# Expert phase rewritten from rolled hardware loops to a uniform unrolled round schedule with four drain rounds

A Trainium2 kernel in raw Bass, reviewed for correctness before it was run.

## The reference

~~~python
import numpy as np
import jax
import jax.numpy as jnp
def _softmax(x, axis=-1):
    return jax.nn.softmax(x, axis=axis)
def _gelu(x):
    return jax.nn.gelu(x, approximate=True)
def _silu(x):
    return jax.nn.silu(x)
def _sigmoid(x):
    return jax.nn.sigmoid(x)
def _layernorm(x, axis=-1, eps=1e-05):
    m = jnp.mean(x, axis=axis, keepdims=True)
    v = jnp.var(x, axis=axis, keepdims=True)
    return (x - m) / jnp.sqrt(v + eps)
def _scatter_add(tgt, idx, src, axis=0):
    return tgt.at[idx].add(src)
def _segment_sum(src, seg, n):
    return jax.ops.segment_sum(src, seg, n)
kernel_name = 'mk_seq_postln_d1_jaxref_r8_15ba76'
def setup_inputs(seed: int=0):
    np.random.seed(seed)
    _w = jnp.asarray
    def _L0_attn_setup():
        import jax, jax.numpy as jnp
        import numpy as np
        D_MODEL = 256
        N_HEADS = 16
        SEQ_LEN = 256
        BATCH = 2
        BIAS_MAX = 8.0
        def alibi_bias(n_heads, seq_len, dtype):
            pos = jnp.arange(1 - seq_len, 1, dtype=dtype)
            m = jnp.arange(1, n_heads + 1, dtype=dtype) * (BIAS_MAX / n_heads)
            slopes = 1.0 / 2.0 ** m
            return pos[None, :] * slopes[:, None]
        key = jax.random.key(seed)
        k1, k2, k3 = jax.random.split(key, 3)
        s = 1.0 / np.sqrt(D_MODEL)
        x = jax.random.normal(k1, (BATCH, SEQ_LEN, D_MODEL), dtype=jnp.float32)
        Wqkv = jax.random.normal(k2, (3 * D_MODEL, D_MODEL), dtype=jnp.float32) * s
        b_qkv = jnp.zeros((3 * D_MODEL,), dtype=jnp.float32)
        Wout = jax.random.normal(k3, (D_MODEL, D_MODEL), dtype=jnp.float32) * s
        b_out = jnp.zeros((D_MODEL,), dtype=jnp.float32)
        return {'x': x, 'Wqkv': Wqkv, 'b_qkv': b_qkv, 'Wout': Wout, 'b_out': b_out}
    _L0_attn_in = _L0_attn_setup()
    def _L0_ffn_setup():
        import jax, jax.numpy as jnp
        import numpy as np
        TOP_K = 8
        key = jax.random.key(seed)
        k0, k1, k2, k3, k4 = jax.random.split(key, 5)
        B, S, H = (1, 128, 256)
        E, I = (64, 96)
        return {'hidden_states': jax.random.normal(k0, (B, S, H), dtype=jnp.float32), 'gate_w': jax.random.normal(k1, (E, H), dtype=jnp.float32) * 0.02, 'w1': jax.random.normal(k2, (E, H, I), dtype=jnp.float32) * 0.02, 'w3': jax.random.normal(k3, (E, H, I), dtype=jnp.float32) * 0.02, 'w2': jax.random.normal(k4, (E, I, H), dtype=jnp.float32) * 0.02}
    _L0_ffn_in = _L0_ffn_setup()
    _d = {'L0_attn_x': _L0_attn_in['x'], 'L0_attn_Wqkv': _L0_attn_in['Wqkv'], 'L0_attn_b_qkv': _L0_attn_in['b_qkv'], 'L0_attn_Wout': _L0_attn_in['Wout'], 'L0_attn_b_out': _L0_attn_in['b_out'], 'L0_ffn_gate_w': _L0_ffn_in['gate_w'], 'L0_ffn_w1': _L0_ffn_in['w1'], 'L0_ffn_w3': _L0_ffn_in['w3'], 'L0_ffn_w2': _L0_ffn_in['w2']}
    _x0 = _d['L0_attn_x']
    _d['L0_attn_x'] = jax.random.normal(jax.random.fold_in(jax.random.key(seed), 1), (2, 512, 256), dtype=_x0.dtype)
    del _x0
    return _d
def reference(L0_attn_x, L0_attn_Wqkv, L0_attn_b_qkv, L0_attn_Wout, L0_attn_b_out, L0_ffn_gate_w, L0_ffn_w1, L0_ffn_w3, L0_ffn_w2):
    def _L0_attn_ref(x, Wqkv, b_qkv, Wout, b_out):
        import jax, jax.numpy as jnp
        import numpy as np
        D_MODEL = 256
        N_HEADS = 16
        SEQ_LEN = 256
        BATCH = 2
        BIAS_MAX = 8.0
        def alibi_bias(n_heads, seq_len, dtype):
            pos = jnp.arange(1 - seq_len, 1, dtype=dtype)
            m = jnp.arange(1, n_heads + 1, dtype=dtype) * (BIAS_MAX / n_heads)
            slopes = 1.0 / 2.0 ** m
            return pos[None, :] * slopes[:, None]
        B, S, D = x.shape
        H = N_HEADS
        hd = D // H
        scale = 1.0 / jnp.sqrt(jnp.asarray(hd, dtype=x.dtype))
        qkv = x @ Wqkv.T + b_qkv
        q, k, v = jnp.split(qkv, 3, axis=-1)
        q = q.reshape(B, S, H, hd)
        k = k.reshape(B, S, H, hd)
        v = v.reshape(B, S, H, hd)
        scores = jnp.einsum('bqhd,bkhd->bhqk', q, k) * scale
        bias = alibi_bias(H, S, x.dtype)
        scores = scores + bias[None, :, None, :]
        causal = jnp.tril(jnp.ones((S, S), dtype=bool))
        scores = jnp.where(causal[None, None, :, :], scores, jnp.asarray(-1000000000.0, dtype=x.dtype))
        p = jax.nn.softmax(scores, axis=-1)
        ctx = jnp.einsum('bhqk,bkhd->bqhd', p, v).reshape(B, S, D)
        return ctx @ Wout.T + b_out
    def _L0_ffn_ref(hidden_states, gate_w, w1, w3, w2):
        import jax, jax.numpy as jnp
        import numpy as np
        TOP_K = 8
        B, S, H = hidden_states.shape
        x = hidden_states.reshape(-1, H)
        T = x.shape[0]
        E = gate_w.shape[0]
        logits = x.astype(jnp.float32) @ gate_w.T
        probs = jax.nn.softmax(logits, axis=-1)
        topk_w, topk_idx = jax.lax.top_k(probs, TOP_K)
        topk_w = topk_w / (jnp.sum(topk_w, axis=-1, keepdims=True) + 1e-20)
        combine_w = jnp.zeros((T, E), dtype=probs.dtype).at[jnp.arange(T)[:, None], topk_idx].add(topk_w)
        g = jnp.einsum('th,ehi->tei', x, w1)
        u = jnp.einsum('th,ehi->tei', x, w3)
        a = jax.nn.silu(g) * u
        y = jnp.einsum('te,tei,eih->th', combine_w.astype(x.dtype), a, w2)
        return y.reshape(B, S, H)
    x = L0_attn_x
    x = _layernorm(x + _L0_attn_ref(x, L0_attn_Wqkv, L0_attn_b_qkv, L0_attn_Wout, L0_attn_b_out), axis=-1)
    x = _layernorm(x + _L0_ffn_ref(x, L0_ffn_gate_w, L0_ffn_w1, L0_ffn_w3, L0_ffn_w2), axis=-1)
    return x
_drawn_inputs = setup_inputs
def setup_inputs(seed=0):
    import zlib
    import numpy as np
    out = dict(_drawn_inputs(seed))
    spreads = {'L0_attn_b_qkv': (0.0, 0.1), 'L0_attn_b_out': (0.0, 0.1)}
    factors = {'L0_ffn_gate_w': 8.0, 'L0_ffn_w1': 8.0, 'L0_ffn_w3': 8.0, 'L0_ffn_w2': 8.0}
    for name, (base, spread) in spreads.items():
        noise = np.random.default_rng([zlib.crc32(name.encode()), seed]).standard_normal(out[name].shape)
        drawn = base * np.exp(spread * noise) if base else spread * noise
        out[name] = jnp.asarray(drawn.astype(out[name].dtype))
    for name, factor in factors.items():
        out[name] = (out[name] * factor).astype(out[name].dtype)
    return out
~~~

## The kernel before

This version passed the check below.

Parts that the change does not touch are left out, as marked.

~~~python
from contextlib import ExitStack
import numpy as np
import concourse.bass as bass
from concourse import mybir
F32 = mybir.dt.float32
BF16 = mybir.dt.bfloat16
F16 = mybir.dt.float16
I32 = mybir.dt.int32
U32 = mybir.dt.uint32
ALU = mybir.AluOpType
ACT = mybir.ActivationFunctionType
AX = mybir.AxisListType
P = 128
NEG = -1.0e30
SLOTS = 3
PU = 8
PRING = 4
def alibi_rows(heads, seq):
    pos = np.arange(1 - seq, 1, dtype=np.float32)
    m = np.arange(1, heads + 1, dtype=np.float32) * np.float32(8.0 / heads)
    slopes = (np.float32(1.0) / np.float32(2.0) ** m).astype(np.float32)
    bias = slopes[:, None] * pos[None, :]
    rows = np.full((6, heads, seq), 0x3F80, dtype=np.uint16)
    for j in range(3):
        top = bias.view(np.uint32) >> 16
        rows[j] = top
        bias = bias - (top << 16).view(np.float32)
    return rows
def layer(nc, x, w_qkv, b_qkv, w_out, b_out, gate_w, w1, w3, w2, out):
    B, S, D = x.shape
    H, HD = 16, D // 16
    E, _, I = w1.shape
    TOPK = 8
    T = B * S // P
    TB = S // P
    KC = D // P
    G = 4
    UNITS = B * H // G
    NT = E + (B * S * TOPK - E) // P + 1
    EPS = 1e-5
    x_tiles = x.rearrange("b (t p) d -> p (b t) d", p=P)
    out_tiles = out.rearrange("b (t p) d -> (b t) p d", p=P)
    with ExitStack() as ctx:
        def sem(name):
            return ctx.enter_context(nc.semaphore(name))
        def dram(name, shape, dt):
            return nc.dram_tensor(name, shape, dt, kind="Internal").ap()
        k_rows = nc.inline_tensor(alibi_rows(H, S), "alibi_rows")
        k_rows = (k_rows if isinstance(k_rows, bass.AP) else k_rows.ap()).bitcast(BF16)
        stack_d = dram("stack_d", (B, 4, 8, 6 * HD, S), BF16)
        x1_d = dram("x1_d", (B * S, D), F32)
        y_d = dram("y_d", (NT * P, D), F32)
        def sb(name, shape, dt, c=ctx):
            return c.enter_context(nc.sbuf_tensor(name, shape, dt))
        w13 = sb("w13", [P, E, 2, KC, I], F32)
        X = sb("X", [P, T, D], F32)
        ident = sb("ident", [P, P], F32)
# ... lines 58 to 65 left out
        VH = HD + 1
        V = sb("V", [P, T, H * VH + 16], F32, att)
# ... lines 68 to 73 left out
        WT = sb("WT", [P, KC, 3 * D], F32, pro)
# ... lines 75 to 85 left out
        PT = sb("PT", [P, PRING, 2, S], F32, att)
        ctxT = sb("ctxT", [P, B, 4, S], F32, att)
        OT = sb("OT", [P, S], F32, att)
# ... lines 89 to 96 left out
        L = sb("L", [P, T, E], F32)
# ... lines 98 to 101 left out
        sl8 = sb("sl8", [P, T, 8], F32)
        slot_u = sb("slot_u", [P, T, 8], U32)
        slot_i = sb("slot_i", [P, T, 8], I32)
        part_i = sb("part_i", [P, 2, T, 8], I32)
        part_f = sb("part_f", [P, 2, T, 8], F32)
        upper = sb("upper", [P, P], BF16)
        onesb = sb("onesb", [P, P], BF16)
        onesf = sb("onesf", [P, E], F32)
        iota_f = sb("iota_f", [P, P], F32)
        iota_h = sb("iota_h", [P, P], F16)
        tok = sb("tok", [P, T], F32)
        cnt = sb("cnt", [P, 4, E], F32)
        cnt_i = sb("cnt_i", [P, 2, E], I32)
        te = sb("te", [P, E + 1], F32)
        te_row = sb("te_row", [1, NT], I32)
        ids = sb("ids", [P, NT], U32)
        zs = sb("zs", [P, 4, T], F32)
        wk = sb("wk", [P, T, 8], F32)
        junk = sb("junk", [P, E], F32)
        ohA = sb("ohA", [P, 4, P], F16)
        ohB = sb("ohB", [P, 4, P], F16)
        NG = 4
        gx = sb("gx", [P, NG, D], F32)
        gxT = sb("gxT", [P, 2, KC, P], F32)
        silu = sb("silu", [P, 2, I], F32)
        act_a = sb("act_a", [P, 2, I], F32)
        aT = sb("aT", [I, 2, P], F32)
        yo = sb("yo", [P, 4, D], F32)
        ps = ctx.enter_context(nc.psum_tensor("ps", [P, 8, 512], F32))
        x_in = [sem(f"x_in{b}") for b in range(B)]
        wqkv_in = sem("wqkv_in"); bias_in = sem("bias_in"); wo_in = sem("wo_in"); rows_in = sem("rows_in")
        consts = sem("consts"); pads = sem("pads")
        pe_job = sem("pe_job"); act_job = sem("act_job"); dve_job = sem("dve_job")
        part1 = sem("part1"); rest1 = sem("rest1"); part2 = sem("part2"); part3 = sem("part3")
# ... lines 136 to 160 left out
        def evacuated(eng, i):
            mine = jobs[i][0] in on_act
            n = sum((j[0] in on_act) == mine for j in jobs[:i + 1])
            eng.wait_ge(act_job if mine else dve_job, n)
        uses = []
        for u in range(2):
# ... lines 167 to 173 left out
        def slot_free(eng, use):
            n = uses.index(use)
            if n >= SLOTS:
                kind, i = uses[n - SLOTS]
                eng.wait_ge(max_done if kind == "A" else exp_done, i + 1)
        def slot(use):
            return ps[:, 2 * slot_of[use]:2 * slot_of[use] + 2, :]
# ... lines 181 to 199 left out
        def _(sp):
            sp.dma_start(w_raw[:, :, :], w_qkv.rearrange("(r p) d -> p r d", p=P)).then_inc(wqkv_in, 16)
            for b in range(B):
                sp.dma_start(X[:, b * TB:(b + 1) * TB, :], x_tiles[:, b * TB:(b + 1) * TB, :]).then_inc(x_in[b], 16)
            sp.dma_start(bqk[:, :], b_qkv[0:2 * D].rearrange("(c p) -> p c", p=P),
                         allow_slow_non_contiguous=True).then_inc(bias_in, 16)
            sp.dma_start(bv[:, :], b_qkv[2 * D:3 * D].partition_broadcast(P)).then_inc(bias_in, 16)
            sp.dma_start(bo[:, :], b_out.partition_broadcast(P)).then_inc(bias_in, 16)
            sp.dma_start(wo_raw[:, :, :], w_out.rearrange("(c p) d -> p c d", p=P)).then_inc(wo_in, 16)
            sp.dma_start(gate_raw[:, :], gate_w).then_inc(wo_in, 16)
            sp.dma_start(Ks[96:102, :, :, :], k_rows.rearrange("r (s g) t -> r s g t", s=4)).then_inc(rows_in, 16)
            sp.dma_start(Qs[96:99, :, :, :], k_rows[3:6].rearrange("r (s g) t -> r s g t", s=4)).then_inc(rows_in, 16)
            def write_pieces(r):
                _, b, m = qk_jobs[r]
                order = (0, 0, 0, 1, 1, 2) if m < 2 else (0, 1, 2, 0, 1, 0)
                waits = {0: part1, 1: part2, 2: part3}
                for piece in range(3):
                    sp.wait_ge(waits[piece], r + 1)
                    for j in range(6):
                        if order[j] == piece:
                            sp.dma_start(stack_d[b, m, :, j * HD:(j + 1) * HD, :],
                                         qk_p[:, r % 2, piece, :]).then_inc(pieces_out[r % 2], 16)
            def read_stack(u):
                b, g = divmod(u, 4)
                for r in (4 * b + 2 * (g // 2), 4 * b + 2 * (g // 2) + 1):
                    sp.wait_ge(pieces_out[r % 2], 96 * (r // 2 + 1))
                if u >= 4:
                    sp.wait_ge(b_done, (u - 3) * 8)
                h0 = G * (g % 2)
                for dst, m in ((Qs, g // 2), (Ks, 2 + g // 2)):
                    sp.dma_start(dst[0:96, g, :, :],
                                 stack_d[b, m, h0:h0 + G, :, :].rearrange("h r t -> r h t")).then_inc(stack_in[g], 16)
            def load_w13(n):
                e = slice(4 * n, 4 * n + 4)
                for j, w in enumerate((w1, w3)):
                    sp.dma_start(w13[:, e, j, :, :].rearrange("p e c i -> p e (c i)"),
                                 w[e].rearrange("e (p c) i -> p e (c i)", c=KC)).then_inc(w13_in, 16)
            for r in range(len(qk_jobs)):
                write_pieces(r)
# ... lines 239 to 241 left out
            for u in range(4, UNITS):
                for n in range(4):
                    load_w13(4 * (u - 4) + n)
                read_stack(u)
            sp.wait_ge(y_ready, T)
            sp.wait_ge(x1_ready, T)
            for n in range(8):
                sp.dma_start(w2s[:, 8 * n:8 * n + 8, :], w2[8 * n:8 * n + 8].rearrange("e i d -> i e d")).then_inc(w2_in, 16)
            sp.dma_start(x1_d.rearrange("(t p) d -> p t d", p=P), X[:, :, :]).then_inc(x1_out, 16)
            with sp.Fori(0, NT // 4) as n:
                for i in range(4):
                    sp.wait_ge(yo_ready, 4 * n + (i + 1))
                    sp.dma_start(y_d[bass.ds((4 * n + i) * P, P), :], yo[:, i, :]).then_inc(y_out[i], 16)
            for t in range(T):
                sp.wait_ge(fin_ready, t + 1)
                sp.dma_start(out_tiles[t], X[:, t, :]).then_inc(out_done, 16)
            sp.wait_ge(out_done, 16 * T)
        @block.gpsimd
        def _(pool):
            n = 0
            def step(ins):
                nonlocal n
                n += 1
                ins.then_inc(pool_step, 1)
                pool.wait_ge(pool_step, n)
            step(pool.memset(ident[:, :], 1.0))
            step(pool.affine_select(out=ident[:, :], in_=ident[:, :], compare_op=ALU.is_equal, fill=0.0, base=0,
                                    pattern=[[-1, P]], channel_multiplier=1))
            step(pool.memset(wo_pad[:, :, :], 0.0))
            pool.tensor_copy(identb[:, :], ident[:, :]).then_inc(consts, 1)
            step(pool.memset(maskA[:, :], 0.0))
            step(pool.memset(maskB[:, :], 0.0))
            pool.affine_select(out=maskA[:, :], in_=maskA[:, :], compare_op=ALU.is_ge, fill=NEG, base=0,
                               pattern=[[-1, P]], channel_multiplier=1).then_inc(consts, 1)
            pool.affine_select(out=maskB[:, :], in_=maskB[:, :], compare_op=ALU.is_ge, fill=NEG, base=0,
                               pattern=[[1, P]], channel_multiplier=-1).then_inc(consts, 1)
            step(pool.memset(sumsel[:, :], 1.0))
            pool.affine_select(out=sumsel[:, :].rearrange("p (a b) -> p a b", a=4),
                               in_=sumsel[:, :].rearrange("p (a b) -> p a b", a=4), compare_op=ALU.is_equal, fill=0.0,
                               base=-16, pattern=[[-32, 4], [0, 32]], channel_multiplier=1).then_inc(consts, 1)
            pool.memset(V[:, :, :], 1.0).then_inc(consts, 1)
            pool.wait_ge(wo_in, 32)
            pool.tensor_copy(wo_pad[:, :, :].rearrange("p c (h d) -> p c h d", d=32)[:, :, :, 0:HD],
# ... lines 285 to 294 left out
                    pool.dma_start(Qs[99 + j:100 + j, u % 4, :, :], mT[G * j:G * j + G, u % 2, :]).then_inc(mrow_in[u % 4], 16)
            pool.wait_ge(x1_ready, T)
            step(pool.memset(upper[:, :], 1.0))
            pool.affine_select(out=upper[:, :], in_=upper[:, :], compare_op=ALU.is_gt, fill=0.0, base=0,
                               pattern=[[1, P]], channel_multiplier=-1).then_inc(consts, 1)
            pool.memset(onesb[:, :], 1.0).then_inc(consts, 1)
            pool.memset(onesf[:, :], 1.0).then_inc(consts, 1)
            pool.iota(slot_i[:, :, :].rearrange("p a b -> p (a b)")[:, 0:T], pattern=[[P, T]], base=0,
                      channel_multiplier=1).then_inc(pool_step, 1)
            pool.iota(ids[:, :].bitcast(I32), pattern=[[1, NT]], base=0, channel_multiplier=0).then_inc(pool_step, 1)
            n += 2
            pool.wait_ge(pool_step, n)
            pool.tensor_copy(tok[:, :], slot_i[:, :, :].rearrange("p a b -> p (a b)")[:, 0:T]).then_inc(consts, 1)
            pool.tensor_copy(iota_h[:, :], ids[:, :].bitcast(I32)).then_inc(consts, 1)
            pool.wait_ge(x1_out, 16)
            pool.wait_ge(ids_ready, 1)
            for i in range(NT):
                if i >= NG:
                    pool.wait_ge(t_ps, i + 1 - NG)
                pool.indirect_dma_start(gx[:, i % NG, :], None, x1_d,
                                        bass.IndirectOffsetOnAxis(ids[:, i:i + 1], 0)).then_inc(gx_in[i % NG], 16)
            for q in y_out:
                pool.wait_ge(q, 16 * (NT // 4))
            pool.wait_ge(t_ps, NT)
            for n in range(T * TOPK):
                t, k = divmod(n, TOPK)
                if n >= 8:
                    pool.wait_ge(rows_used, n - 7)
                pool.indirect_dma_start(rows[:, n % 8, :], None, y_d,
                                        bass.IndirectOffsetOnAxis(slot_u[:, t, k:k + 1], 0)).then_inc(row_in[n % 8], 16)
        @block.scalar
        def _(act):
            def job(i):
# ... lines 328 to 330 left out
                if kind == "wT":
                    g = jobs[i][1]
                    act.copy(WT[:, :, :].rearrange("p c n -> p (c n)")[:, 512 * g:512 * g + 512], bank).then_inc(act_job, 1)
                elif kind == "woT":
                    g = jobs[i][1]
                    act.copy(WoT[:, :, :].rearrange("p g n -> p (g n)")[:, 512 * g:512 * g + 512], bank).then_inc(act_job, 1)
                else:
                    act.copy(gateT[:, :, :].rearrange("p c e -> p (c e)"), bank[:, 0:KC * E]).then_inc(act_job, 1)
            r = 0
            for i, j in enumerate(jobs):
                if j[0] in on_act:
                    job(i)
                elif j[0] == "qk":
                    if r >= 2:
                        act.wait_ge(pieces_out[r % 2], 96 * (r // 2))
                    act.wait_ge(dve_job, sum(q[0] not in on_act for q in jobs[:i + 1]))
                    act.copy(qk_p[:, r % 2, 0, :], qk_f[:, r % 2, :]).then_inc(part1, 1)
                    act.wait_ge(rest1, r + 1)
                    act.copy(qk_p[:, r % 2, 1, :], qk_r[:, r % 2, :]).then_inc(part2, 1)
                    r += 1
            def max_rows(u):
                act.wait_ge(mT_ps, u + 1)
                if u >= 2:
                    act.wait_ge(mrow_in[(u - 2) % 4], 48 * ((u - 2) // 4 + 1))
                act.copy(mT[:, u % 2, :], ps[0:3 * G, 7, :]).then_inc(mT_ready, 1)
            def probs(u, kb, hp):
                n = u * 8 + 2 * kb + hp
# ... lines 358 to 360 left out
                N = S - kb * P
                act.activation(PT[:, n % PRING, :, 0:N], slot(("B", n))[:, :, 0:N], ACT.Exp).then_inc(exp_done, 1)
            def heads_out(u):
                act.wait_ge(pv_done, 8 * (u + 1))
                if u >= 1:
                    act.wait_ge(ctx_ready, u)
                act.copy(OT[:, :], ps[:, 6, :]).then_inc(ot_ready, 1)
            act.wait_ge(pe_job, len(jobs))
            act.wait_ge(part3, len(qk_jobs))
# ... lines 370 to 382 left out
            act.activation(rstd[:, :], rstd[:, :], ACT.Sqrt).then_inc(ln_sd, 1)
            for t in range(T):
                act.wait_ge(r_xT_ps, t + 1)
                if t >= 2:
                    act.wait_ge(r_log_ps, t - 1)
                act.copy(x1T[:, t % 2, :, :].rearrange("p c n -> p (c n)"), ps[:, t % 2, 0:KC * P]).then_inc(r_xT, 1)
            act.wait_ge(shifted, 1)
            act.activation(Wc[:, :, :], Wc[:, :, :], ACT.Exp).then_inc(exps, 1)
            act.wait_ge(te_ps, 1)
            act.copy(te_row[:, :], ps[0:1, 6, 0:NT]).then_inc(te_out, 1)
            act.wait_ge(oh_used, T * TOPK)
            act.copy(ids[:, :], ps[:, 7, 0:NT]).then_inc(ids_ready, 1)
            def gate(i, b):
                act.wait_ge(gu_ps, i + 1)
                act.activation(silu[:, b, :], ps[:, 2 + b, 0:I], ACT.Silu).then_inc(silu_ready, 1)
            def y_store(i, b, j):
                act.wait_ge(y_ps, i + 1)
                if j is not None:
                    act.wait_ge(y_out[b], 16 * j)
                act.copy(yo[:, b, :], ps[:, 6 + b % 2, 0:D]).then_inc(yo_ready, 1)
            for i in range(4):
                gate(i, i % 2)
            y_store(0, 0, None)
            gate(4, 0); y_store(1, 1, None)
            gate(5, 1); y_store(2, 2, None)
            gate(6, 0); y_store(3, 3, None)
            gate(7, 1); y_store(4, 0, 1)
            with act.Fori(2, NT // 4) as j:
                for i in range(4):
                    gate(4 * j + i, i % 2)
                    y_store(4 * j + (i - 3), (i + 1) % 4, j - 1 + (i == 3))
            y_store(NT - 3, 1, NT // 4 - 1)
            y_store(NT - 2, 2, NT // 4 - 1)
            y_store(NT - 1, 3, NT // 4 - 1)
            act.wait_ge(ln_var, 2)
            for t in range(T):
                act.wait_ge(ln_var, t + 2)
                act.activation(rstd[:, t:t + 1], rstd[:, t:t + 1], ACT.Sqrt).then_inc(ln_sd, 1)
        @block.vector
        def _(dve):
            n_step = 0
            def step(ins):
                nonlocal n_step
# ... lines 426 to 436 left out
            for i, j in enumerate(jobs):
# ... lines 438 to 443 left out
                elif j[0] == "qk":
# ... lines 445 to 447 left out
                    dve.tensor_scalar(qk_f[:, r % 2, :], bank, bqk[:, m:m + 1], 0.25 if m < 2 else 1.0,
                                      ALU.add, ALU.mult).then_inc(dve_job, 1)
                    if r >= 1:
                        rest(r - 1)
# ... lines 452 to 454 left out
                elif j[0] == "v":
                    for t in (2 * j[1], 2 * j[1] + 1):
                        if t == 0:
                            dve.wait_ge(consts, 5)
                        ins = dve.tensor_tensor(V[:, t, 0:H * VH].rearrange("p (h d) -> p h d", d=VH)[:, :, 0:HD],
                                                bank[:, (t % 2) * D:(t % 2) * D + D].rearrange("p (h d) -> p h d", d=HD),
# ... lines 461 to 480 left out
            def normalise(u):
                b, g = divmod(u, 4)
                dve.wait_ge(sums_ps, u + 1)
                step(dve.reciprocal(Lr[:, :], ps[:, 7, :]))
                dve.tensor_tensor(ctxT[:, b, g, :], OT[:, :], Lr[:, :], ALU.mult).then_inc(ctx_ready, 1)
            def residual(t):
                dve.wait_ge(proj_ps, t + 1)
# ... lines 488 to 518 left out
            step(ins)
            dve.tensor_scalar(rstd[:, :], mv[:, :, 1], EPS, None, ALU.add).then_inc(ln_var, 1)
            dve.wait_ge(ln_sd, 1)
            step(dve.reciprocal(rstd[:, :], rstd[:, :]))
            for t in range(T):
                dve.tensor_scalar(X[:, t, :], X[:, t, :], mv[:, t, 0:1], rstd[:, t:t + 1],
                                  ALU.subtract, ALU.mult).then_inc(x1_ready, 1)
            for t in range(T):
                dve.wait_ge(r_log_ps, t + 1)
                step(dve.tensor_copy(L[:, t, :], ps[:, 2 + t % 2, 0:E]))
                step(dve.max(top8[:, t, :], L[:, t, :]))
                dve.match_replace(out=Sl[:, t, :], in_to_replace=top8[:, t, :], in_values=L[:, t, :],
                                  imm_value=-3.0e38).then_inc(r_log, 1)
            dve.wait_ge(r_log, T)
            dve.tensor_tensor(Mk[:, :, :], Sl[:, :, :], L[:, :, :], ALU.not_equal).then_inc(mask_ready, 1)
            dve.tensor_tensor(Wc[:, :, :], L[:, :, :], top8[:, :, 0:1].broadcast_to((P, T, E)), ALU.subtract).then_inc(shifted, 1)
            dve.wait_ge(pos_ps, 2)
            step(dve.tensor_scalar(cnt_i[:, 0, :], ps[:, 5, 0:E], float(P - 1), None, ALU.add))
            step(dve.tensor_scalar(cnt_i[:, 1, :], cnt_i[:, 0, :], 7, None, ALU.logical_shift_right))
            step(dve.tensor_copy(cnt[:, 0, :], cnt_i[:, 1, :]))
            dve.wait_ge(consts, 10)
            step(dve.tensor_tensor_scan(cnt[:, 1, :], onesf[:, :], cnt[:, 0, :], 0.0, ALU.mult, ALU.add))
            step(dve.tensor_tensor(cnt[:, 2, :], cnt[:, 1, :], cnt[:, 0, :], ALU.subtract))
            step(dve.tensor_scalar(cnt[:, 3, :], cnt[:, 2, :], float(P), 1.0, ALU.mult, ALU.add))
            step(dve.tensor_scalar(te[:, 0:E], cnt[:, 1, :], tok[:, 0:1], None, ALU.is_le))
            step(dve.tensor_reduce(te[:, E:E + 1], te[:, 0:E], AX.X, ALU.add))
            dve.tensor_scalar(te[:, 0:1], te[:, E:E + 1], float(E - 1), None, ALU.min).then_inc(te_ready, 1)
            step(dve.tensor_tensor(Sl[:, :, :], ps[:, 4, :].rearrange("p (t e) -> p t e", e=E),
                                   cnt[:, 3:4, :].broadcast_to((P, T, E)), ALU.add))
            step(dve.tensor_tensor(Sl[:, :, :], Sl[:, :, :], Mk[:, :, :], ALU.mult))
            for t in range(T):
                ins = dve.max(sl8[:, t, :], Sl[:, t, :])
            step(ins)
            step(dve.tensor_scalar(slot_i[:, :, :], sl8[:, :, :], -1.0, None, ALU.add))
            dve.tensor_copy(slot_u[:, :, :], slot_i[:, :, :])
            dve.tensor_scalar(part_i[:, 0], slot_i[:, :, :], P - 1, None, ALU.bitwise_and)
            step(dve.tensor_scalar(part_i[:, 1], slot_i[:, :, :], 7, None, ALU.logical_shift_right))
            step(dve.tensor_copy(part_f[:, :, :, :], part_i[:, :, :, :]))
            for n in range(T * TOPK):
                t, k = divmod(n, TOPK)
                if n >= 4:
                    dve.wait_ge(oh_used, n - 3)
                dve.tensor_scalar(ohA[:, n % 4, :], iota_h[:, :], part_f[:, 0, t, k:k + 1], None, ALU.is_equal)
                dve.tensor_scalar(ohB[:, n % 4, :], iota_h[:, :], part_f[:, 1, t, k:k + 1], tok[:, t:t + 1],
                                  ALU.is_equal, ALU.mult).then_inc(oh_ready, 1)
            dve.wait_ge(exps, 1)
            step(dve.tensor_reduce(zs[:, 0, :], Wc[:, :, :], AX.X, ALU.add))
            step(dve.tensor_tensor(Wc[:, :, :], Wc[:, :, :], Mk[:, :, :], ALU.mult))
            step(dve.tensor_reduce(zs[:, 1, :], Wc[:, :, :], AX.X, ALU.add))
            step(dve.scalar_tensor_tensor(out=zs[:, 2, :], in0=zs[:, 0, :], scalar=1e-20, in1=zs[:, 1, :],
                                          op0=ALU.mult, op1=ALU.add))
            step(dve.reciprocal(zs[:, 3, :], zs[:, 2, :]))
            for t in range(T):
                ins = dve.tensor_scalar(Wc[:, t, :], Wc[:, t, :], zs[:, 3, t:t + 1], None, ALU.mult)
            step(ins)
            def rows_T(i, b):
                dve.wait_ge(t_ps, i + 1)
                dve.tensor_copy(gxT[:, b, :, :].rearrange("p c n -> p (c n)"), ps[:, b, 0:KC * P]).then_inc(gxT_ready, 1)
            def product(i, b):
                dve.wait_ge(silu_ready, i + 1)
                dve.tensor_tensor(act_a[:, b, :], silu[:, b, :], ps[:, 2 + b, I:2 * I], ALU.mult).then_inc(a_ready, 1)
            def hidden_T(i, b, again):
                dve.wait_ge(aT_ps, i + 1)
                if again:
                    dve.wait_ge(y_ps, i - 1)
                dve.tensor_copy(aT[:, b, :], ps[0:I, 4 + b, 0:P]).then_inc(aT_ready, 1)
            rows_T(0, 0)
            rows_T(1, 1); product(0, 0)
            rows_T(2, 0); hidden_T(0, 0, False); product(1, 1)
            rows_T(3, 1); hidden_T(1, 1, False); product(2, 0)
            with dve.Fori(1, NT // 4) as j:
                for i in range(4):
                    rows_T(4 * j + i, i % 2)
                    hidden_T(4 * j + (i - 2), i % 2, True)
                    product(4 * j + (i - 1), 1 - i % 2)
            hidden_T(NT - 2, 0, True)
            product(NT - 1, 1)
            hidden_T(NT - 1, 1, True)
            for t in range(T):
                for k in range(TOPK):
                    if k or t:
                        dve.wait_ge(wk_ready, t * TOPK + k)
                    dve.scalar_tensor_tensor(out=junk[:, :], in0=Sl[:, t, :], scalar=sl8[:, t, k:k + 1], in1=Wc[:, t, :],
                                             op0=ALU.is_equal, op1=ALU.mult, accum_out=wk[:, t, k:k + 1]).then_inc(wk_ready, 1)
            dve.wait_ge(wk_ready, T * TOPK)
            for t in range(T):
                for k in range(TOPK):
# ... lines 606 to 609 left out
                    dve.scalar_tensor_tensor(out=X[:, t, :], in0=rows[:, n % 8, :], scalar=wk[:, t, k:k + 1], in1=X[:, t, :],
                                             op0=ALU.mult, op1=ALU.add).then_inc(rows_used, 1)
                dve.wait_ge(rows_used, (t + 1) * TOPK)
                step(dve.bn_stats(stats[:, t, :], X[:, t, :]))
                step(dve.bn_aggr(mv[:, t, :], stats[:, t, :]))
                dve.tensor_scalar(rstd[:, t:t + 1], mv[:, t, 1:2], EPS, None, ALU.add).then_inc(ln_var, 1)
                dve.wait_ge(ln_sd, t + 2)
                step(dve.reciprocal(rstd[:, t:t + 1], rstd[:, t:t + 1]))
                dve.tensor_scalar(X[:, t, :], X[:, t, :], mv[:, t, 0:1], rstd[:, t:t + 1],
                                  ALU.subtract, ALU.mult).then_inc(fin_ready, 1)
        @block.tensor
        def _(pe):
            pe.wait_ge(consts, 1)
            pe.wait_ge(wqkv_in, 16)
            for i, j in enumerate(jobs):
# ... lines 625 to 654 left out
                else:
                    for c in range(KC):
                        last = pe.transpose(bank[:, c * E:(c + 1) * E], gate_raw[:, c * P:(c + 1) * P], ident[0:E, 0:E])
                last.then_inc(pe_job, 1)
            for i in range(len(jobs) - 8, len(jobs)):
                evacuated(pe, i)
            pe.wait_ge(consts, 5)
            pe.wait_ge(rows_in, 32)
            def scores_A(u, i):
# ... lines 664 to 666 left out
                for hp in range(2):
# ... lines 668 to 670 left out
                    for j in range(2):
# ... lines 672 to 674 left out
                        last = pe.matmul(dst[:, j, i * P:(i + 1) * P], identb[:, :], maskA[:, :], start=False, stop=True)
                    last.then_inc(a_done, 1)
            def scores_B(u, kb):
                s = u % 4
                if kb == 0:
                    pe.wait_ge(mrow_in[s], 48 * (u // 4 + 1))
                for hp in range(2):
# ... lines 682 to 684 left out
                    for j in range(2):
# ... lines 686 to 688 left out
                        last = pe.matmul(dst[:, j, 0:P], identb[:, :], maskB[:, :], start=False, stop=True)
                    last.then_inc(b_done, 1)
            def values(u, kb):
                b, g = divmod(u, 4)
                if kb == 0 and u:
                    pe.wait_ge(ot_ready, u)
                for hp in range(2):
                    n = u * 8 + 2 * kb + hp
                    pe.wait_ge(exp_done, n + 1)
                    for j in range(2):
                        h = 2 * hp + j
                        last = pe.matmul(ps[32 * h:32 * h + 32, 6, kb * P:S],
                                         V[:, b * TB + kb, (G * g + h) * VH:(G * g + h) * VH + 32],
                                         PT[:, n % PRING, j, 0:S - kb * P], start=(kb == 0), stop=(kb == TB - 1))
                    last.then_inc(pv_done, 1)
            def max_rows(u):
                pe.wait_ge(mx3_ready, u + 1)
                misc_free(pe, "T", u)
                for i in range(TB):
                    last = pe.matmul(ps[0:3 * G, 7, i * P:(i + 1) * P],
                                     mx3[:, u % 2, i, :, :].rearrange("p j h -> p (j h)"), identb[:, :], start=True, stop=True)
                last.then_inc(mT_ps, 1)
            def sums(u):
                pe.wait_ge(ot_ready, u + 1)
                misc_free(pe, "L", u)
                pe.matmul(ps[:, 7, :], sumsel[:, :], OT[:, :], start=True, stop=True).then_inc(sums_ps, 1)
            def project(t):
                b = t // TB
                pe.wait_ge(ctx_ready, 4 * (b + 1))
                misc_free(pe, "O", t)
                for g in range(4):
                    last = pe.matmul(ps[:, 7, 0:D], ctxT[:, b, g, (t % TB) * P:(t % TB + 1) * P], WoT[:, g, :],
                                     start=(g == 0), stop=(g == 3))
                last.then_inc(proj_ps, 1)
            for i in range(TB):
                scores_A(0, i)
# ... lines 725 to 745 left out
            for t in range(T):
                pe.wait_ge(x1_ready, t + 1)
                if t >= 2:
                    pe.wait_ge(r_xT, t - 1)
                for c in range(KC):
                    last = pe.transpose(ps[:, t % 2, c * P:(c + 1) * P], X[:, t, c * P:(c + 1) * P], ident[:, :])
                last.then_inc(r_xT_ps, 1)
                pe.wait_ge(r_xT, t + 1)
                if t >= 2:
                    pe.wait_ge(r_log, t - 1)
                for c in range(KC):
                    last = pe.matmul(ps[:, 2 + t % 2, 0:E], x1T[:, t % 2, c, :], gateT[:, c, :], start=(c == 0), stop=(c == KC - 1))
                last.then_inc(r_log_ps, 1)
            pe.wait_ge(consts, 10)
            pe.wait_ge(mask_ready, 1)
            for t in range(T):
                for q in range(t + 1):
                    last = pe.matmul(ps[:, 4, t * E:(t + 1) * E], upper[:, :] if q == t else onesb[:, :], Mk[:, q, :],
                                     start=(q == 0), stop=(q == t))
            last.then_inc(pos_ps, 1)
            for q in range(T):
                last = pe.matmul(ps[:, 5, 0:E], onesb[:, :], Mk[:, q, :], start=(q == 0), stop=(q == T - 1))
            last.then_inc(pos_ps, 1)
            pe.wait_ge(te_ready, 1)
            pe.matmul(ps[0:1, 6, 0:NT], te[:, 0:1], ident[:, :], start=True, stop=True).then_inc(te_ps, 1)
            for n in range(T * TOPK):
                pe.wait_ge(oh_ready, n + 1)
                pe.matmul(ps[:, 7, 0:NT], ohA[:, n % 4, :], ohB[:, n % 4, :], start=(n == 0),
                          stop=(n == T * TOPK - 1)).then_inc(oh_used, 1)
            pe.wait_ge(te_out, 1)
            pe.wait_ge(w13_in, 16 * 2 * E // 4)
            def rows_T(i, g, b, n):
                pe.wait_ge(gx_in[g], n)
                v = gx[:, g, :].rearrange("p (n c) -> p c n", c=KC)
                for c in range(KC):
                    last = pe.transpose(ps[:, b, c * P:(c + 1) * P], v[:, c, :], ident[:, :])
                last.then_inc(t_ps, 1)
            def gate_up(i, b, e):
                pe.wait_ge(gxT_ready, i + 1)
                for c in range(KC):
                    last = pe.matmul(ps[:, 2 + b, 0:2 * I], gxT[:, b, c, :],
                                     w13[:, bass.ds(e, 1), :, c, :].rearrange("p a j i -> p (a j) i"),
                                     start=(c == 0), stop=(c == KC - 1))
                last.then_inc(gu_ps, 1)
            def hidden_T(i, b):
                pe.wait_ge(a_ready, i + 1)
                pe.transpose(ps[0:I, 4 + b, 0:P], act_a[:, b, :], ident[:, :]).then_inc(aT_ps, 1)
            def down(i, b, e, again):
                pe.wait_ge(aT_ready, i + 1)
                if again:
                    pe.wait_ge(yo_ready, i - 1)
                pe.matmul(ps[:, 6 + b, 0:D], aT[:, b, :], w2s[:, bass.ds(e, 1), :].rearrange("p a d -> p (a d)"),
                          start=True, stop=True).then_inc(y_ps, 1)
            def experts_of(start, count):
                return nc.values_load_multi_w_load_instructions(te_row[0:1, bass.ds(start, count)], engines=(pe.engine,),
                                                                min_val=0, max_val=E - 1)[1]
            e = experts_of(0, PU)
            for i in range(PU):
                rows_T(i, i % NG, i % 2, 16 * (i // NG + 1))
                if i >= 2:
                    hidden_T(i - 2, i % 2)
                if i >= 1:
                    gate_up(i - 1, 1 - i % 2, e[i - 1])
                if i == 3:
                    pe.wait_ge(w2_in, 16 * 8)
                if i >= 3:
                    down(i - 3, 1 - i % 2, e[i - 3], i >= 5)
            with pe.Fori(1, NT // PU) as j:
                e = experts_of(PU * j - 4, PU + 4)
                for i in range(PU):
                    rows_T(PU * j + i, i % NG, i % 2, 16 * (PU // NG) * j + 16 * (i // NG + 1))
                    hidden_T(PU * j + (i - 2), i % 2)
                    gate_up(PU * j + (i - 1), 1 - i % 2, e[i + 3])
                    down(PU * j + (i - 3), 1 - i % 2, e[i + 1], True)
            e = experts_of(NT - 4, 4)
            hidden_T(NT - 2, 0); gate_up(NT - 1, 1, e[3]); down(NT - 3, 1, e[1], True)
            hidden_T(NT - 1, 1); down(NT - 2, 0, e[2], True)
            down(NT - 1, 1, e[3], True)
_INS = ['L0_attn_x', 'L0_attn_Wqkv', 'L0_attn_b_qkv', 'L0_attn_Wout', 'L0_attn_b_out', 'L0_ffn_gate_w', 'L0_ffn_w1',
        'L0_ffn_w3', 'L0_ffn_w2']
_OUTS = [((2, 512, 256), 'float32')]
def kernel(**inputs):
    import numpy as _np
    import concourse.bacc as _bacc
    from concourse import mybir as _mybir
    from concourse.bass_utils import run_bass_kernel_spmd as _run
    nc = _bacc.Bacc("TRN2", target_bir_lowering=False, num_devices=1)
    arrays, args = {}, []
    for name in _INS:
        a = _np.ascontiguousarray(inputs[name])
        arrays[f"in_{name}_dram"] = a
        args.append(nc.dram_tensor(f"in_{name}_dram", a.shape, _mybir.dt.from_np(a.dtype), kind="ExternalInput").ap())
    for i, (shape, dtype) in enumerate(_OUTS):
        dt = _mybir.dt.from_np(_np.dtype(dtype))
        args.append(nc.dram_tensor(f"out_{i}_dram", shape, dt, kind="ExternalOutput").ap())
# ... lines 841 to 845 left out
~~~

## The change

The expert phase ran as separate prologues, `Fori` bodies and epilogues on the PE, ACT and DVE, and as one `Fori` loop on the SP. The new version gives each compute engine one `round_(i)` function, run for `ROUNDS = NT + GR` fully unrolled rounds, with static semaphore targets and one expert index loaded per round. The hidden transpose and the down projection each move one round later, so the PE has more slack before waiting on ACT and DVE. The four extra rounds drain the pipeline on padded entries of `ids` and `te_row`, which are set to zero so that they gather token 0 and select expert 0.

~~~diff
--- before.py
+++ after.py
@@ -12,9 +12,9 @@
 AX = mybir.AxisListType
 P = 128
 NEG = -1.0e30
 SLOTS = 3
-PU = 8
+GR = 4
 PRING = 4
 def alibi_rows(heads, seq):
     pos = np.arange(1 - seq, 1, dtype=np.float32)
     m = np.arange(1, heads + 1, dtype=np.float32) * np.float32(8.0 / heads)
@@ -36,8 +36,9 @@
     KC = D // P
     G = 4
     UNITS = B * H // G
     NT = E + (B * S * TOPK - E) // P + 1
+    ROUNDS = NT + GR
     EPS = 1e-5
     x_tiles = x.rearrange("b (t p) d -> p (b t) d", p=P)
     out_tiles = out.rearrange("b (t p) d -> (b t) p d", p=P)
     with ExitStack() as ctx:
@@ -112,10 +113,10 @@
         tok = sb("tok", [P, T], F32)
         cnt = sb("cnt", [P, 4, E], F32)
         cnt_i = sb("cnt_i", [P, 2, E], I32)
         te = sb("te", [P, E + 1], F32)
-        te_row = sb("te_row", [1, NT], I32)
-        ids = sb("ids", [P, NT], U32)
+        te_row = sb("te_row", [1, ROUNDS], I32)
+        ids = sb("ids", [P, ROUNDS], U32)
         zs = sb("zs", [P, 4, T], F32)
         wk = sb("wk", [P, T, 8], F32)
         junk = sb("junk", [P, E], F32)
         ohA = sb("ohA", [P, 4, P], F16)
@@ -247,12 +248,12 @@
             sp.wait_ge(x1_ready, T)
             for n in range(8):
                 sp.dma_start(w2s[:, 8 * n:8 * n + 8, :], w2[8 * n:8 * n + 8].rearrange("e i d -> i e d")).then_inc(w2_in, 16)
             sp.dma_start(x1_d.rearrange("(t p) d -> p t d", p=P), X[:, :, :]).then_inc(x1_out, 16)
-            with sp.Fori(0, NT // 4) as n:
-                for i in range(4):
-                    sp.wait_ge(yo_ready, 4 * n + (i + 1))
-                    sp.dma_start(y_d[bass.ds((4 * n + i) * P, P), :], yo[:, i, :]).then_inc(y_out[i], 16)
+            for g in range(1, ROUNDS // GR):
+                for t in range(GR * g - 4, GR * g):
+                    sp.wait_ge(yo_ready, t + 1)
+                    sp.dma_start(y_d[t * P:(t + 1) * P, :], yo[:, t % 4, :]).then_inc(y_out[t % 4], 16)
             for t in range(T):
                 sp.wait_ge(fin_ready, t + 1)
                 sp.dma_start(out_tiles[t], X[:, t, :]).then_inc(out_done, 16)
             sp.wait_ge(out_done, 16 * T)
@@ -300,16 +301,18 @@
             pool.memset(onesb[:, :], 1.0).then_inc(consts, 1)
             pool.memset(onesf[:, :], 1.0).then_inc(consts, 1)
             pool.iota(slot_i[:, :, :].rearrange("p a b -> p (a b)")[:, 0:T], pattern=[[P, T]], base=0,
                       channel_multiplier=1).then_inc(pool_step, 1)
-            pool.iota(ids[:, :].bitcast(I32), pattern=[[1, NT]], base=0, channel_multiplier=0).then_inc(pool_step, 1)
+            pool.memset(te_row[:, NT:ROUNDS].bitcast(F32), 0.0).then_inc(consts, 1)
+            pool.memset(ids[:, NT:ROUNDS].bitcast(F32), 0.0).then_inc(consts, 1)
+            pool.iota(ids[:, 0:NT].bitcast(I32), pattern=[[1, NT]], base=0, channel_multiplier=0).then_inc(pool_step, 1)
             n += 2
             pool.wait_ge(pool_step, n)
             pool.tensor_copy(tok[:, :], slot_i[:, :, :].rearrange("p a b -> p (a b)")[:, 0:T]).then_inc(consts, 1)
-            pool.tensor_copy(iota_h[:, :], ids[:, :].bitcast(I32)).then_inc(consts, 1)
+            pool.tensor_copy(iota_h[:, :], ids[:, 0:NT].bitcast(I32)).then_inc(consts, 1)
             pool.wait_ge(x1_out, 16)
             pool.wait_ge(ids_ready, 1)
-            for i in range(NT):
+            for i in range(ROUNDS):
                 if i >= NG:
                     pool.wait_ge(t_ps, i + 1 - NG)
                 pool.indirect_dma_start(gx[:, i % NG, :], None, x1_d,
                                         bass.IndirectOffsetOnAxis(ids[:, i:i + 1], 0)).then_inc(gx_in[i % NG], 16)
@@ -388,33 +391,25 @@
                 act.copy(x1T[:, t % 2, :, :].rearrange("p c n -> p (c n)"), ps[:, t % 2, 0:KC * P]).then_inc(r_xT, 1)
             act.wait_ge(shifted, 1)
             act.activation(Wc[:, :, :], Wc[:, :, :], ACT.Exp).then_inc(exps, 1)
             act.wait_ge(te_ps, 1)
-            act.copy(te_row[:, :], ps[0:1, 6, 0:NT]).then_inc(te_out, 1)
+            act.copy(te_row[:, 0:NT], ps[0:1, 6, 0:NT]).then_inc(te_out, 1)
             act.wait_ge(oh_used, T * TOPK)
-            act.copy(ids[:, :], ps[:, 7, 0:NT]).then_inc(ids_ready, 1)
-            def gate(i, b):
-                act.wait_ge(gu_ps, i + 1)
-                act.activation(silu[:, b, :], ps[:, 2 + b, 0:I], ACT.Silu).then_inc(silu_ready, 1)
-            def y_store(i, b, j):
-                act.wait_ge(y_ps, i + 1)
-                if j is not None:
-                    act.wait_ge(y_out[b], 16 * j)
-                act.copy(yo[:, b, :], ps[:, 6 + b % 2, 0:D]).then_inc(yo_ready, 1)
-            for i in range(4):
-                gate(i, i % 2)
-            y_store(0, 0, None)
-            gate(4, 0); y_store(1, 1, None)
-            gate(5, 1); y_store(2, 2, None)
-            gate(6, 0); y_store(3, 3, None)
-            gate(7, 1); y_store(4, 0, 1)
-            with act.Fori(2, NT // 4) as j:
-                for i in range(4):
-                    gate(4 * j + i, i % 2)
-                    y_store(4 * j + (i - 3), (i + 1) % 4, j - 1 + (i == 3))
-            y_store(NT - 3, 1, NT // 4 - 1)
-            y_store(NT - 2, 2, NT // 4 - 1)
-            y_store(NT - 1, 3, NT // 4 - 1)
+            act.copy(ids[:, 0:NT], ps[:, 7, 0:NT]).then_inc(ids_ready, 1)
+            def round_(i):
+                if i >= 1:
+                    t = i - 1
+                    act.wait_ge(gu_ps, t + 1)
+                    act.activation(silu[:, t % 2, :], ps[:, 2 + t % 2, 0:I], ACT.Silu).then_inc(silu_ready, 1)
+                if i >= 4:
+                    t = i - 4
+                    act.wait_ge(y_ps, t + 1)
+                    if t >= 4:
+                        act.wait_ge(y_out[t % 4], 16 * (t // 4))
+                    act.copy(yo[:, t % 4, :], ps[:, 6 + t % 2, 0:D]).then_inc(yo_ready, 1)
+            for g in range(ROUNDS // GR):
+                for i in range(GR * g, GR * g + GR):
+                    round_(i)
             act.wait_ge(ln_var, 2)
             for t in range(T):
                 act.wait_ge(ln_var, t + 2)
                 act.activation(rstd[:, t:t + 1], rstd[:, t:t + 1], ACT.Sqrt).then_inc(ln_sd, 1)
@@ -535,9 +530,9 @@
             dve.wait_ge(pos_ps, 2)
             step(dve.tensor_scalar(cnt_i[:, 0, :], ps[:, 5, 0:E], float(P - 1), None, ALU.add))
             step(dve.tensor_scalar(cnt_i[:, 1, :], cnt_i[:, 0, :], 7, None, ALU.logical_shift_right))
             step(dve.tensor_copy(cnt[:, 0, :], cnt_i[:, 1, :]))
-            dve.wait_ge(consts, 10)
+            dve.wait_ge(consts, 12)
             step(dve.tensor_tensor_scan(cnt[:, 1, :], onesf[:, :], cnt[:, 0, :], 0.0, ALU.mult, ALU.add))
             step(dve.tensor_tensor(cnt[:, 2, :], cnt[:, 1, :], cnt[:, 0, :], ALU.subtract))
             step(dve.tensor_scalar(cnt[:, 3, :], cnt[:, 2, :], float(P), 1.0, ALU.mult, ALU.add))
             step(dve.tensor_scalar(te[:, 0:E], cnt[:, 1, :], tok[:, 0:1], None, ALU.is_le))
@@ -570,31 +565,25 @@
             step(dve.reciprocal(zs[:, 3, :], zs[:, 2, :]))
             for t in range(T):
                 ins = dve.tensor_scalar(Wc[:, t, :], Wc[:, t, :], zs[:, 3, t:t + 1], None, ALU.mult)
             step(ins)
-            def rows_T(i, b):
+            def round_(i):
                 dve.wait_ge(t_ps, i + 1)
-                dve.tensor_copy(gxT[:, b, :, :].rearrange("p c n -> p (c n)"), ps[:, b, 0:KC * P]).then_inc(gxT_ready, 1)
-            def product(i, b):
-                dve.wait_ge(silu_ready, i + 1)
-                dve.tensor_tensor(act_a[:, b, :], silu[:, b, :], ps[:, 2 + b, I:2 * I], ALU.mult).then_inc(a_ready, 1)
-            def hidden_T(i, b, again):
-                dve.wait_ge(aT_ps, i + 1)
-                if again:
-                    dve.wait_ge(y_ps, i - 1)
-                dve.tensor_copy(aT[:, b, :], ps[0:I, 4 + b, 0:P]).then_inc(aT_ready, 1)
-            rows_T(0, 0)
-            rows_T(1, 1); product(0, 0)
-            rows_T(2, 0); hidden_T(0, 0, False); product(1, 1)
-            rows_T(3, 1); hidden_T(1, 1, False); product(2, 0)
-            with dve.Fori(1, NT // 4) as j:
-                for i in range(4):
-                    rows_T(4 * j + i, i % 2)
-                    hidden_T(4 * j + (i - 2), i % 2, True)
-                    product(4 * j + (i - 1), 1 - i % 2)
-            hidden_T(NT - 2, 0, True)
-            product(NT - 1, 1)
-            hidden_T(NT - 1, 1, True)
+                dve.tensor_copy(gxT[:, i % 2, :, :].rearrange("p c n -> p (c n)"), ps[:, i % 2, 0:KC * P]).then_inc(gxT_ready, 1)
+                if i >= 3:
+                    t = i - 3
+                    dve.wait_ge(aT_ps, t + 1)
+                    if t >= 2:
+                        dve.wait_ge(y_ps, t - 1)
+                    dve.tensor_copy(aT[:, t % 2, :], ps[0:I, 4 + t % 2, 0:P]).then_inc(aT_ready, 1)
+                if i >= 1:
+                    t = i - 1
+                    dve.wait_ge(silu_ready, t + 1)
+                    dve.tensor_tensor(act_a[:, t % 2, :], silu[:, t % 2, :], ps[:, 2 + t % 2, I:2 * I],
+                                      ALU.mult).then_inc(a_ready, 1)
+            for g in range(ROUNDS // GR):
+                for i in range(GR * g, GR * g + GR):
+                    round_(i)
             for t in range(T):
                 for k in range(TOPK):
                     if k or t:
                         dve.wait_ge(wk_ready, t * TOPK + k)
@@ -755,9 +744,9 @@
                     pe.wait_ge(r_log, t - 1)
                 for c in range(KC):
                     last = pe.matmul(ps[:, 2 + t % 2, 0:E], x1T[:, t % 2, c, :], gateT[:, c, :], start=(c == 0), stop=(c == KC - 1))
                 last.then_inc(r_log_ps, 1)
-            pe.wait_ge(consts, 10)
+            pe.wait_ge(consts, 12)
             pe.wait_ge(mask_ready, 1)
             for t in range(T):
                 for q in range(t + 1):
                     last = pe.matmul(ps[:, 4, t * E:(t + 1) * E], upper[:, :] if q == t else onesb[:, :], Mk[:, q, :],
@@ -773,55 +762,40 @@
                 pe.matmul(ps[:, 7, 0:NT], ohA[:, n % 4, :], ohB[:, n % 4, :], start=(n == 0),
                           stop=(n == T * TOPK - 1)).then_inc(oh_used, 1)
             pe.wait_ge(te_out, 1)
             pe.wait_ge(w13_in, 16 * 2 * E // 4)
-            def rows_T(i, g, b, n):
-                pe.wait_ge(gx_in[g], n)
-                v = gx[:, g, :].rearrange("p (n c) -> p c n", c=KC)
+            e = {}
+            def round_(i):
+                pe.wait_ge(gx_in[i % NG], 16 * (i // NG + 1))
+                v = gx[:, i % NG, :].rearrange("p (n c) -> p c n", c=KC)
                 for c in range(KC):
-                    last = pe.transpose(ps[:, b, c * P:(c + 1) * P], v[:, c, :], ident[:, :])
+                    last = pe.transpose(ps[:, i % 2, c * P:(c + 1) * P], v[:, c, :], ident[:, :])
                 last.then_inc(t_ps, 1)
-            def gate_up(i, b, e):
-                pe.wait_ge(gxT_ready, i + 1)
-                for c in range(KC):
-                    last = pe.matmul(ps[:, 2 + b, 0:2 * I], gxT[:, b, c, :],
-                                     w13[:, bass.ds(e, 1), :, c, :].rearrange("p a j i -> p (a j) i"),
-                                     start=(c == 0), stop=(c == KC - 1))
-                last.then_inc(gu_ps, 1)
-            def hidden_T(i, b):
-                pe.wait_ge(a_ready, i + 1)
-                pe.transpose(ps[0:I, 4 + b, 0:P], act_a[:, b, :], ident[:, :]).then_inc(aT_ps, 1)
-            def down(i, b, e, again):
-                pe.wait_ge(aT_ready, i + 1)
-                if again:
-                    pe.wait_ge(yo_ready, i - 1)
-                pe.matmul(ps[:, 6 + b, 0:D], aT[:, b, :], w2s[:, bass.ds(e, 1), :].rearrange("p a d -> p (a d)"),
-                          start=True, stop=True).then_inc(y_ps, 1)
-            def experts_of(start, count):
-                return nc.values_load_multi_w_load_instructions(te_row[0:1, bass.ds(start, count)], engines=(pe.engine,),
-                                                                min_val=0, max_val=E - 1)[1]
-            e = experts_of(0, PU)
-            for i in range(PU):
-                rows_T(i, i % NG, i % 2, 16 * (i // NG + 1))
-                if i >= 2:
-                    hidden_T(i - 2, i % 2)
+                e[i] = pe.value_load(te_row[0:1, i:i + 1], min_val=0, max_val=E - 1)
+                if i >= 3:
+                    t = i - 3
+                    pe.wait_ge(a_ready, t + 1)
+                    pe.transpose(ps[0:I, 4 + t % 2, 0:P], act_a[:, t % 2, :], ident[:, :]).then_inc(aT_ps, 1)
                 if i >= 1:
-                    gate_up(i - 1, 1 - i % 2, e[i - 1])
-                if i == 3:
-                    pe.wait_ge(w2_in, 16 * 8)
-                if i >= 3:
-                    down(i - 3, 1 - i % 2, e[i - 3], i >= 5)
-            with pe.Fori(1, NT // PU) as j:
-                e = experts_of(PU * j - 4, PU + 4)
-                for i in range(PU):
-                    rows_T(PU * j + i, i % NG, i % 2, 16 * (PU // NG) * j + 16 * (i // NG + 1))
-                    hidden_T(PU * j + (i - 2), i % 2)
-                    gate_up(PU * j + (i - 1), 1 - i % 2, e[i + 3])
-                    down(PU * j + (i - 3), 1 - i % 2, e[i + 1], True)
-            e = experts_of(NT - 4, 4)
-            hidden_T(NT - 2, 0); gate_up(NT - 1, 1, e[3]); down(NT - 3, 1, e[1], True)
-            hidden_T(NT - 1, 1); down(NT - 2, 0, e[2], True)
-            down(NT - 1, 1, e[3], True)
+                    t = i - 1
+                    pe.wait_ge(gxT_ready, t + 1)
+                    for c in range(KC):
+                        last = pe.matmul(ps[:, 2 + t % 2, 0:2 * I], gxT[:, t % 2, c, :],
+                                         w13[:, bass.ds(e[t], 1), :, c, :].rearrange("p a j i -> p (a j) i"),
+                                         start=(c == 0), stop=(c == KC - 1))
+                    last.then_inc(gu_ps, 1)
+                if i >= 4:
+                    t = i - 4
+                    pe.wait_ge(aT_ready, t + 1)
+                    if t >= 2:
+                        pe.wait_ge(yo_ready, t - 1)
+                    else:
+                        pe.wait_ge(w2_in, 16 * 8)
+                    pe.matmul(ps[:, 6 + t % 2, 0:D], aT[:, t % 2, :], w2s[:, bass.ds(e.pop(t), 1), :].rearrange("p a d -> p (a d)"),
+                              start=True, stop=True).then_inc(y_ps, 1)
+            for g in range(ROUNDS // GR):
+                for i in range(GR * g, GR * g + GR):
+                    round_(i)
 _INS = ['L0_attn_x', 'L0_attn_Wqkv', 'L0_attn_b_qkv', 'L0_attn_Wout', 'L0_attn_b_out', 'L0_ffn_gate_w', 'L0_ffn_w1',
         'L0_ffn_w3', 'L0_ffn_w2']
 _OUTS = [((2, 512, 256), 'float32')]
 def kernel(**inputs):
~~~

## The check

The check is the build for the chip, then a run in the instruction-level simulator with its race detector on. The run must end, and the outputs must be finite and agree with the reference within bounds. The ways it can end:

A. it passes
B. a data race: two accesses to the same memory (SBUF, PSUM or DRAM) that nothing orders, a PSUM bank conflict among them
C. a semaphore race: a wait that different increments can meet, or an increment or clear that is not ordered with a wait and can change what the wait sees
D. deadlock or hang: instructions wait on each other for ever, whether the build finds the cycle, the simulator stops, or the run times out
E. NaN or inf turns up in an output or on the way
F. wrong values: finite, but they differ from the reference by more than the check allows
G. a read of memory that was never written or still holds another tile's data, or an access out of bounds
H. the build refuses the kernel: no space, an operand or instruction that the hardware rules do not allow, or a check of the builder such as low-precision accumulation
I. the chip stops the program with an error

## The review, before the run

Sizes: T = 8, KC = 2, NT = 64 + 8128//128 + 1 = 128, ROUNDS = 132, giving 33 groups of four. SP covers `range(1, 33)`, so t runs 0..127 and exactly NT tiles are stored.

**Deadlock.** PE round i runs T(i), H(i-3), G(i-1), D(i-4).
- H needs product(i-3), from DVE round i-2.
- G needs the row copy i-1, from DVE round i-1.
- D needs the aT copy i-4 (DVE round i-1) and `yo_ready >= i-5` (ACT round i-2).
- DVE round i needs T(i) and H(i-3) from PE round i, D(i-5) from PE round i-1, and silu(i-1). ACT round i needs G(i-1) and D(i-4).

The PE depends only on earlier rounds of the others, so there is no cycle. Pool needs T(i-4).

**PSUM reuse, by bank.**
- Banks 0/1: T(i) overwrites T(i-2). G(i-2) in round i-1 already waited `gxT_ready >= i-1`.
- Banks 2/3: G(i-1) overwrites G(i-3), which ACT and DVE read. The later hidden transpose is the tight spot here. H(i-3), just before it, waits `a_ready >= i-2`, which is product(i-3). That product followed silu(i-3), so the wait is exactly enough.
- Banks 4/5: H(i-3) overwrites H(i-5). D(i-5) in round i-1 waited `aT_ready >= i-4`.
- Banks 6/7: D(t) waits `yo_ready >= t-1`. For t = 0, 1 the old readers are the `te_row` copy (`te_out`) and the `ids` copy (`ids_ready`, then Pool, then `gx_in`). Both are ordered, and `w2_in` is awaited.

**SBUF reuse.**
- `gxT`: T(i) follows G(i-2) on the PE, and DVE waits `t_ps >= i+1`.
- `act_a`: product(i-1) follows the wait `aT_ps >= i-2` in the same DVE round.
- `aT`: the wait `y_ps >= t-1` covers D(t-2).
- `silu`: `gu_ps >= t+1` comes after the PE's wait `a_ready >= t-1`.
- `yo`: `y_out[t % 4] >= 16*(t//4)`, with one store in flight per semaphore.
- `gx`: Pool waits `t_ps >= i-3`, with one gather in flight per `gx_in`.

**Counts.**
- `consts` gets 5 early increments, 5 old late ones and 2 new memsets, so 12. Both late waits were raised to 12.
- `pool_step` still gains two, from the two iotas.
- `gx_in` reaches 33·16 = 528, and PE round 131 waits for that.
- `y_out` reaches 32·16 = 512, as Pool expects.
- Producers reach `gu_ps` 131, `silu_ready` 131, `aT_ps` 129 and `y_ps` 128. The largest waits are 131, 131, 129 and 128.

**Padding.** Pool does not wait directly on its memset of `ids[:, NT:ROUNDS]` before the indirect DMA reads it. The Trainium skill's GPSIMD page says consecutive Pool instructions are not a barrier between its cores, so this needs a semaphore path. One exists: memset, `consts` 12, PE, `oh_used`, ACT, `ids_ready`, Pool. The `te_row` pad is covered by the PE's own wait at 12. ACT writes only `0:NT` of each, so the zeros survive. All-zero bits are integer 0, a valid row and expert.

**Drain rounds.** Tiles 128..131 never reach `yo` or `y_d`. D(127) is the last PE operation, so waiting on `y_out` also means every `gx` and weight read has ended. Late DVE copies touch only `gxT`, `aT` and `act_a`.

**Indices.** `e[t]` is loaded in round t, used by G in round t+1 and popped by D in round t+4. At most five are needed at once, against twelve in the old loop.

**Numerics.** The same operations run on the same data. Rows stored to `y_d` are unchanged.

**Least trusted.** The build. `te_row` and `ids` each grow by 16 bytes per partition beside large tiles: `w13` is 96 KiB, and `w2s`, if it holds all 64 experts in F32, is 64 KiB. The full SBUF map is not visible. There are also 132 straight-line `pe.value_load` calls in place of the batched load, which rely on registers being recycled. Nothing visible shows either failing.

Chances: A 83%, B 3%, C 2%, D 2%, E 1%, F 2%, G 2%, H 4%, I 1%.

Forecast: A.

## The result

The version passed the check.

## Which parts matter

Each of these was run through the same check:

- the change without its part at lines 308 to 416 (from `pool.tensor_copy(iota_h[:, :], ids[:, :].bitcast(I32)).then_inc(consts`) of the kernel before: was refused by the build ("AssertionError: tensor_copy free size mismatch: AP[0] has 128 elements per partition, AP[1] has 132 elements per partition /   line 823, in kernel: layer(nc, *args) /   line 260, in layer: @block.gpsimd")
- the change without its part at lines 539 to 596 (from `dve.wait_ge(consts, 10)`) of the kernel before: deadlocked ("DeadlockException: Deadlock detected! / simulate(): machine quiescent with 6 timeline(s) still parked — deadlock: /   core 0 I-10281: parked on SemWait { wait: SyncWait { sync_type: semaphore, id: 163, ant_name: Some("gxT_ready"), wait_mode: sem_ge_imm, wait_value: Some(129), wait_reg: None }, receive_overhead_ns: 12 }")

## Why

**Trip counts.** NT is 64 + 8128//128 + 1 = 128, and ROUNDS is 132.

- PE, ACT and DVE each run `for g in range(ROUNDS // GR)` over four rounds, so 33 · 4 = 132.
- Pool issues 132 gathers.
- SP runs `range(1, ROUNDS // GR)`, which stores tiles 0..127.

The engines agree on every target:

- `gxT_ready` is raised 132 times, and the PE asks for at most 131.
- `a_ready` reaches 131 against a largest wait of 129, and `aT_ready` reaches 129 against 128.
- `gu_ps` reaches 131, which ACT's last round needs.

**What the second run decides.** With the DVE part left out, DVE keeps the old schedule: four row copies before its loop and 31 · 4 inside it, 128 in all. In code order, the new PE's round 129 holds the hidden transpose of 126, then the gate/up matmul of t = 128. Its wait `pe.wait_ge(gxT_ready, t + 1)` asks for 129. The hidden transpose of 127 comes later, in round 130. DVE's last expert-phase statement is `hidden_T(NT - 1, 1, True)`, which needs that later transpose.

The PE therefore waits for a 129th copy that the old DVE never makes. DVE waits for a transpose that the PE has not reached. The printed park, `gxT_ready` with `wait_value: Some(129)`, matches the PE side. The DVE side is read from the code, because the other parked timelines are not printed.

**What the first run decides.** `ids` grew to 132 columns while `iota_h` stayed at 128. Without `ids[:, 0:NT].bitcast(I32)` on the copy, the build refused the kernel with 128 against 132 elements. That run stopped there, so it says nothing about the Pool and ACT lines in the same part.

**Order inside the rounds.** On ACT and DVE the PE depends only on earlier rounds; gather i on Pool waits for the transpose of i-4. In round i:

- The hidden transpose of i-3 needs DVE round i-2.
- The gate/up matmul of i-1 needs DVE round i-1.
- The down projection of i-4 needs DVE round i-1 and ACT round i-2.

No cycle can form.

**PSUM banks.**

- Banks 2 and 3: before gate/up of i-1 overwrites i-3, the PE has passed `pe.wait_ge(a_ready, t + 1)` with t = i-3. That product itself waited for the Silu of the same tile.
- Banks 6 and 7: `pe.wait_ge(yo_ready, t - 1)` covers the copy of t-2. Asking for `t - 2` would drop that order (not run).
- `aT` (SBUF): DVE waits `y_ps` at `t - 1`, so the down projection of t-2 has read the buffer.

**Padding.** The zeros in `te_row` and `ids` add two increments to `consts`, and both late waits became 12. With both at 10, either wait could be met before the copies to `tok` and `iota_h`, which follow the new memsets on Pool. The second run also had DVE at 10, but the old DVE schedule was there too and a deadlock is what it reported. It therefore does not isolate that wait.

Pool's own read of the padded `ids` is ordered by `consts`, the PE, `oh_used`, ACT and `ids_ready`. ACT's copies write only `0:NT`, so the zeros survive. Leaving the pads unwritten would have made the last four gathers and index loads read undefined memory (not run).

**Drain.** Tiles 128..131 never reach `yo`. The down projection of 127 is the last PE work, so Pool's wait on `y_out` also covers the extra work: row transposes of four tiles, gate/up matmuls of three and one hidden transpose.

**Not settled.** No run removes a single wait, so each PSUM and SBUF order above rests on reading plus the clean pass. The pass shows that the build accepted the 132 `pe.value_load` calls and the wider tiles. It does not show how much room remains.

## On a chip

No chip run is shown, so behaviour and speed there stay open, including instruction fetch for the unrolled expert phase. The Trainium skill's "ScalarE: Activation LUTs" page says activations are table approximations with per-function error budgets. Nothing shown says how closely the simulator's Silu, Exp and Sqrt follow those tables.

## The review in hindsight

The forecast was right. The deciding step was the list of dependencies for PE round i, closed by "The PE depends only on earlier rounds of the others, so there is no cycle", together with the produced and awaited totals. The run with the DVE part left out failed on this kind of total, a PE wait of 129 on `gxT_ready` against 128 copies. The review's Counts section lists `gu_ps`, `silu_ready`, `aT_ps` and `y_ps` but omits `gxT_ready` itself, although the new totals of 132 raised and 131 awaited are easy to count.

A second small gap is the widened `ids`. The review checked ACT's `0:NT` writes but not the slice on the copy into `iota_h`, the line on which the other left-out run was refused. The shapes `iota_h` `[P, P]` and `ids` `[P, ROUNDS]` show the need for it.

The handling of the padding was sound. It did not trust Pool's program order and named the full semaphore path back to `ids_ready`. The place it trusted least, the build with its wider tiles and many `pe.value_load` calls, was a reasonable thing to leave open, and the pass closed it.

## What to carry to other kernels

When a pipeline gains drain rounds, recount every semaphore as raised against largest wait on all engines together. One engine left at the old count can park the others: in the run with the old DVE schedule the PE stopped at the gate/up matmul of the first extra tile, 128. When a buffer is widened for padding, find every whole-tile use of it and slice those that pair with a tile of the old size; here the build refused one such copy. A read on Pool of bytes that another Pool core may have written needs a semaphore path or an explicit drain, since the GPSIMD page says consecutive Pool instructions are not a barrier between its cores.
